# A change to a kernel

A Trainium2 kernel in raw Bass. Each change is traced through the code before it is run; then its result is given, and at the end why.

## The inputs

From the reference program:

~~~python
kernel_name = 'mk_flamingo_gated_d2_seqx_r4_5cc3b9'
~~~

The reference program's inputs, by name, type and shape:

~~~text
x: float32 [2, 1024, 256]
ctx_1024: float32 [2, 77, 256]
fside_Bx16xSxS2_0: float32 [2, 16, 1024, 77]
mask_BxS2_bf0: bool [2, 77]
g_xattn: float32 [2]
g_ffn: float32 [2]
L0_xattn_wq: float32 [256, 256]
L0_xattn_bq: float32 [256]
L0_xattn_wk: float32 [256, 256]
L0_xattn_bk: float32 [256]
L0_xattn_wv: float32 [256, 256]
L0_xattn_bv: float32 [256]
L0_xattn_wo: float32 [256, 256]
L0_xattn_bo: float32 [256]
L0_ffn_gate_w: float32 [8, 256]
L0_ffn_gate_b: float32 [8]
L0_ffn_expert_bias: float32 [8]
L0_ffn_w1: float32 [8, 256, 1024]
L0_ffn_b1: float32 [8, 1024]
L0_ffn_w2: float32 [8, 1024, 256]
L0_ffn_b2: float32 [8, 256]
L1_xattn_Wq: float32 [256, 256]
L1_xattn_bq: float32 [256]
L1_xattn_Wk: float32 [256, 256]
L1_xattn_bk: float32 [256]
L1_xattn_Wv: float32 [256, 256]
L1_xattn_bv: float32 [256]
L1_xattn_Wo: float32 [256, 256]
L1_xattn_bo: float32 [256]
L1_ffn_w_freq_real: float32 [256, 256]
L1_ffn_w_freq_imag: float32 [256, 256]
L1_ffn_bias: float32 [256]
~~~

## The kernel

This version passes the check below. Parts that the changes do not touch are left out, as marked.

~~~python
from contextlib import ExitStack
import concourse.bass as bass
from concourse import mybir
ALU = mybir.AluOpType
ACT = mybir.ActivationFunctionType
AX_X = mybir.AxisListType.X
F32 = mybir.dt.float32
U32 = mybir.dt.uint32
I32 = mybir.dt.int32
U8 = mybir.dt.uint8
P = 128
B, S, D = 2, 1024, 256
KEYS = 77
HEADS, HD = 16, 16
NJ = S // P
NT = B * NJ
DC = D // P
QH = 4
QK = QH * KEYS
UH = 8
UK = UH * KEYS
NW = 5
TW = -(-UK // NW)
UP = NW * TW
WH = 3
HV = HD + 1
FIRST_HEAD = [min(w * TW // KEYS, UH - WH) for w in range(NW)]
NE, FF = 8, 1024
# ... lines 29 to 32 left out
LAG_POST = 9
# ... lines 34 to 45 left out
def flamingo_kernel(nc, a, out):
    with ExitStack() as ctx:
        def sb(name, shape, dt=F32):
            return ctx.enter_context(nc.sbuf_tensor(name, shape, dt))
        def sem(name):
            return ctx.enter_context(nc.semaphore(name))
# ... lines 52 to 54 left out
        wide = sb("wide", [P, B * HEADS * NJ * KEYS])
        x_sb = sb("x_sb", [P, NT, D])
        s_sb = sb("s_sb", [P, 4, UP])
# ... lines 58 to 61 left out
        on_sb = sb("on_sb", [P, B, D])
        oT_sb = sb("oT_sb", [P, B, DC, P])
        b2t_sb = sb("b2t_sb", [P, D])
        kbd = sb("kbd", [P, DC, B, QH, KEYS])
        vblk = sb("vblk", [P, B, NW, DC, WH, HV])
# ... lines 67 to 71 left out
        mx_sb = sb("mx_sb", [P, 4, 8])
        rs_sb = sb("rs_sb", [P, HEADS])
        no_key = sb("no_key", [P, NT])
        in_st, in_mv = sb("in_st", [P, B, 6]), sb("in_mv", [P, B, 2])
        in_ve, in_rs = sb("in_ve", [P, B]), sb("in_rs", [P, B])
        po_st, po_mv = sb("po_st", [P, B, 6]), sb("po_mv", [P, B, 2])
        po_ve, po_rs = sb("po_ve", [P, B]), sb("po_rs", [P, B])
        mean_all, rstd_all = sb("mean_all", [P, NT]), sb("rstd_all", [P, NT])
        logit = sb("logit", [P, NT, NE])
        power = sb("power", [P, 2])
        cols = sb("cols", [P, 8])
        tg = sb("tg", [P, 4])
        b1T = sb("b1T", [P, NE * FC])
        gwT = sb("gwT", [P, DC, NE])
        gb = sb("gb", [P, 2, NE])
        slot_u = sb("slot_u", [P, NT], U32)
        tile_e = sb("tile_e", [P, MT + 1], I32)
        last_w1 = (NE - 1) * DC * FF
        pen = w1_sb[:, last_w1:last_w1 + B * NJ * KEYS].rearrange("p (b j k) -> p b j k", b=B, j=NJ)
# ... lines 91 to 95 left out
        causal = w1_sb[:, st0 + 3072:st0 + 3072 + NJ * KEYS].rearrange("p (j k) -> p j k", j=NJ)
        padraw = w1_sb[:, st0 + 3712:st0 + 3712 + 64].bitcast(U8)[:, 0:B * KEYS].rearrange("p (b k) -> p b k", b=B)
        padrow = w1_sb[:, st0 + 3776:st0 + 3776 + B * KEYS].rearrange("p (b k) -> p b k", b=B)
        PAIR = B * HEADS * 2 * KEYS
        w2_sb = wide[:, 0:NE * FC * D]
        XN0 = NJ // 2 * PAIR - NT * D
        xn_all = wide[:, XN0:XN0 + NT * D].rearrange("p (t d) -> p t d", d=D)
        y_all = xn_all
        wk1, wv1 = mat(wide, (NE - 1) * FC * D), mat(wide, (NE - 1) * FC * D + 512)
        flat = s_sb[:, :, :].rearrange("p a c -> p (a c)")
        ptf = pt_sb[:, :, :].rearrange("p a c -> p (a c)")
        ctx_at = 4 * UP - B * D
        ctx_sb = flat[0:KEYS, ctx_at:ctx_at + B * D].rearrange("p (b d) -> p b d", b=B)
# ... lines 109 to 111 left out
        ctxT = ptf[:, 0:DC * B * CTX_COPIES * KEYS].rearrange("p (cb n) -> p cb n", cb=DC * B)
        kb_at = DC * B * CTX_COPIES * KEYS
        kb_sb = ptf[:, kb_at:kb_at + DC * B * KEYS].rearrange("p (c n) -> p c n", c=DC)
        wfr = on_sb[:, :, :]
# ... lines 116 to 122 left out
        s_pad = s_sb[:, :, UK:UP]
# ... lines 124 to 126 left out
        score_ps = ctx.enter_context(nc.psum_tensor("score_ps", [P, 2, 512], F32))
        pt_ps = ctx.enter_context(nc.psum_tensor("pt_ps", [P, 2, 512], F32))
        o_ps = ctx.enter_context(nc.psum_tensor("o_ps", [P, B, 512], F32))
        in_ps = ctx.enter_context(nc.psum_tensor("in_ps", [P, 512], F32))
        out_ps = ctx.enter_context(nc.psum_tensor("out_ps", [P, 512], F32))
# ... lines 132 to 136 left out
        x_in = [sem("x_in0"), sem("x_in1")]
        raw_in = [sem(f"raw_in{i}") for i in range(4)]
        bias_in = [sem(f"bias_in{i}") for i in range(NJ // 2)]
# ... lines 140 to 145 left out
        pads_ready, pen_made, pen_done = sem("pads_ready"), sem("pen_made"), sem("pen_done")
# ... lines 147 to 151 left out
        names = ("ctx_T ctx_ev k_done kbd_ready v_done v_ready in_st in_mv in_ve in_rs scored s_taken maxed "
                 "exp_done pt_done pt_ev pv_done rs_ready on_done oT_done oT_ev wo_done resid po_st po_mv "
                 "po_ve po_rs po_xn po_T po_ev po_done po_read xn_done xnT_done xnT_ev q_done q_ev xb_done").split()
        L = [{n: sem(f"{n}_{l}") for n in names} for l in range(2)]
        subbed, in_x, fb_done = sem("subbed"), sem("in_x"), sem("fb_done")
# ... lines 157 to 162 left out
        gathered = [sem(f"gathered{i}") for i in range(NJ)]
        y_ready, x_out = sem("y_ready"), sem("x_out")
        def wait(eng, s, value):
            if not isinstance(value, int) or value > 0:
                eng.wait_ge(s, value)
        def unit_on(j, k, back=0):
            return not isinstance(j, int) or 0 <= 4 * j + k - back < UNITS
        def tile_on(j, m):
            return not isinstance(j, int) or 0 <= m < NT
        def attention_steps(eng, body):
# ... lines 173 to 182 stand in the diff
        x_v = a["x"].rearrange("b (p j) d -> p b j d", j=NJ)
        out_v = out.rearrange("b (p j) d -> p b j d", j=NJ)
        bias_v = a["fside_Bx16xSxS2_0"].rearrange("b h (p j) k -> b p h (j k)", j=NJ)
        ctx_v = a["ctx_1024"].rearrange("b k d -> k b d")
        def bcast(row):
            return row.rearrange("(o n) -> o n", o=1).to_broadcast([P, row.shape[0]])
        def bias_heads(j, b, h0, n):
            at = (j // 2) * PAIR + b * HEADS * 2 * KEYS + h0 * 2 * KEYS
            v = wide[:, bass.ds(at, n * 2 * KEYS)].rearrange("p (h i k) -> p h i k", h=n, i=2)
            return v[:, :, bass.ds(j % 2, 1), :]
        def ptT(w):
            return pt_ps[0:TW, w // 4, w % 4 * P:(w % 4 + 1) * P]
        def at_most_tiles(j, count):
            return min(count, NT) if isinstance(j, int) else count
        block = ctx.enter_context(nc.Block())
        @block.sync
        def _(sp):
# ... lines 200 to 203 left out
            def load_bias(i):
                for b in range(B):
                    at = i * PAIR + b * HEADS * 2 * KEYS
                    sp.dma_start(wide[:, at:at + HEADS * 2 * KEYS].rearrange("p (h n) -> p h n", h=HEADS),
                                 bias_v[b, :, :, 2 * i * KEYS:2 * (i + 1) * KEYS]).then_inc(bias_in[i], 16)
            load_raw(0)
            load_raw(1)
            for i in range(2):
                part = slice(0, 2) if i == 0 else slice(2, NJ)
                for b in range(B):
                    xb = x_sb[:, b * NJ:(b + 1) * NJ, :]
                    sp.dma_start(xb[:, part, :], x_v[:, b, part, :]).then_inc(x_in[i], 16)
# ... lines 216 to 222 left out
            for i in range(2, NJ // 2):
# ... lines 224 to 231 left out
            sp.dma_start(xs_dram.rearrange("(r p) d -> p r d", p=P),
                         zero_sb.unsqueeze(1).to_broadcast([P, MT, D])).then_inc(zeroed, 16)
# ... lines 234 to 236 left out
            sp.wait_ge(L[0]["k_done"], 1)
            sp.wait_ge(L[0]["v_done"], B)
# ... lines 239 to 241 left out
            for i in range(NJ // 2):
                sp.wait_ge(bias_in[i], 16 * B)
                sp.sem_inc(bias_ready, 1)
            for e in range(NE - 1):
                last_pair = ((e + 1) * FC * D - 1) // PAIR
                sp.wait_ge(L[0]["s_taken"], 8 * (last_pair + 1))
                load_w2(e, w2_in)
            sp.wait_ge(L[0]["s_taken"], UNITS)
            sp.dma_start(wk1, a["L1_xattn_Wk"].rearrange("(c p) n -> p c n", c=DC)).then_inc(l1w_in, 16)
            sp.dma_start(wv1, a["L1_xattn_Wv"].rearrange("(c p) n -> p c n", c=DC)).then_inc(l1w_in, 16)
            sp.wait_ge(L[0]["pt_done"], UNITS)
# ... lines 253 to 255 left out
            sp.wait_ge(L[0]["wo_done"], NT)
# ... lines 257 to 260 left out
            sp.wait_ge(L[0]["po_done"], NT)
# ... lines 262 to 264 left out
            sp.wait_ge(L[1]["k_done"], 1)
            sp.wait_ge(L[1]["v_done"], B)
            sp.wait_ge(scattered, 16 * NT)
            def load_xs(t):
                wait(sp, xsT_done, t)
                sp.dma_start(xs_sb, xs_dram[bass.ds(t * P, P), :]).then_inc(xs_in, 16)
# ... lines 271 to 274 left out
            with sp.Fori(2, MT) as t:
                load_xs(t)
            for i in range(NJ):
                sp.wait_ge(gathered[i], 16 * B)
                sp.sem_inc(y_ready, B)
            with sp.Fori(0, NJ) as j:
                for b in range(B):
                    sp.wait_ge(L[1]["po_read"], 2 * j + b + 1)
                    sp.dma_start(out_v[:, b, bass.ds(j, 1), :], x_sb[:, bass.ds(b * NJ + j, 1), :]).then_inc(x_out, 16)
            sp.wait_ge(x_out, 16 * NT)
        @block.tensor
        def _(pe):
            def prepare(l):
                s = L[l]
                wk, wv = (wkT, wvT) if l == 0 else (wk1, wv1)
                pe.wait_ge(ctx_in if l == 0 else ctx1_in, 16)
                for c in range(DC):
                    for b in range(B):
                        at = (c * B + b) * KEYS
                        t = nc.tensor.transpose(score_ps[:, 1, at:at + KEYS], ctx_sb[:, b, c * P:(c + 1) * P],
                                                ident[0:KEYS, 0:KEYS])
# ... lines 296 to 301 left out
                for oc in range(DC):
                    for ic in range(DC):
                        t = nc.tensor.matmul(score_ps[:, 0, oc * B * KEYS:(oc + 1) * B * KEYS],
                                             wk[:, ic, oc * P:(oc + 1) * P], ctxT[:, ic * B:(ic + 1) * B, 0:KEYS],
# ... lines 306 to 324 left out
            def attend(l):
                s = L[l]
                def transpose_x(m, b):
                    pe.wait_ge(s["xn_done"], m + 1)
                    wait(pe, s["q_ev"], m)
# ... lines 330 to 346 left out
                if l == 0:
                    pe.wait_ge(s["kbd_ready"], QH)
                def step(j, k):
                    if unit_on(j, k):
# ... lines 351 to 353 left out
                        wait(pe, s["s_taken"], 4 * j + k)
# ... lines 355 to 359 left out
                        t.then_inc(s["scored"], 1)
                    if k % 2 == 0:
                        m, b = 2 * j + k // 2 - 3, (k // 2 + 1) % 2
                        if tile_on(j, m):
                            pe.wait_ge(s["on_done"], m + 1)
                            wait(pe, s["resid"], m)
# ... lines 366 to 370 left out
                            t.then_inc(s["oT_done"], 1)
# ... lines 372 to 374 left out
                    if unit_on(j, k, LAG_T):
                        k2 = (k - LAG_T) % 4
                        pe.wait_ge(s["exp_done"], 4 * j + k - LAG_T + 1)
                        wait(pe, s["pt_ev"], 4 * j + k - LAG_T)
                        for w in range(NW):
                            t = nc.tensor.transpose(ptT(w), s_sb[:, k2, w * TW:(w + 1) * TW], ident)
                        t.then_inc(s["pt_done"], 1)
                    if k % 2 == 0:
                        m = 2 * j + (k - LAG_POST - 1) // 2
                        if tile_on(j, m):
# ... lines 385 to 391 left out
                            t.then_inc(s["po_done"], 1)
                        m = 2 * j + k // 2 - 3
                        if tile_on(j, m):
# ... lines 395 to 399 left out
                            t.then_inc(s["wo_done"], 1)
                    if unit_on(j, k, LAG_V):
# ... lines 402 to 405 left out
                        if c == 0:
                            wait(pe, s["on_done"], 2 * j + (k - LAG_V) // 2 - 1)
# ... lines 408 to 415 left out
                        t.then_inc(s["pv_done"], 1)
                    if k % 2 == 1:
                        m = 2 * j + (k - LAG_POST) // 2
                        if tile_on(j, m):
                            pe.wait_ge(s["po_xn"], m + 1)
                            wait(pe, s["po_read"], m)
                            pe.wait_ge(s["resid"], at_most_tiles(j, m + 2))
# ... lines 423 to 479 left out
            pe.wait_ge(L[1]["kbd_ready"], QH)
            pe.wait_ge(L[1]["v_ready"], B * DC)
            def turn_xs(t):
                pe.wait_ge(xs_in, 16 * (t + 1))
                wait(pe, xsT_ev, t)
# ... lines 485 to 489 left out
            def hidden(t, e):
                pe.wait_ge(xsT_ev, t + 1)
                wait(pe, h_ev_a, t)
                wait(pe, h_ev_v, t)
# ... lines 494 to 499 left out
            def turn_h(t):
                pe.wait_ge(h_ev_a, t + 1)
                pe.wait_ge(h_ev_v, t + 1)
                wait(pe, hT_ev_a, t)
                wait(pe, hT_ev_v, t)
# ... lines 505 to 508 left out
            def outputs(t, e):
                pe.wait_ge(hT_ev_a, t + 1)
                pe.wait_ge(hT_ev_v, t + 1)
                wait(pe, y_ev, t)
# ... lines 513 to 535 left out
        def _(act):
            def copy(out_, in_, s):
                nc.scalar.activation(out_, in_, ACT.Copy).then_inc(s, 1)
            def attend(l):
                s = L[l]
                def keep_xT(m):
                    act.wait_ge(s["xnT_done"], m + 1)
                    wait(act, s["q_done"], m)
                    copy(xnT_sb[:, :, :].rearrange("p c t -> p (c t)"), in_ps[:, 0:D], s["xnT_ev"])
                def keep_q(m, b):
                    act.wait_ge(s["q_done"], m + 1)
                    wait(act, s["scored"], 2 * m - 2)
# ... lines 548 to 552 left out
                def step(j, k):
                    if k % 2 == 0:
# ... lines 555 to 558 left out
                        if tile_on(j, m):
                            act.wait_ge(s["oT_done"], m + 1)
                            copy(oT_sb[:, b, :, :].rearrange("p c t -> p (c t)"), out_ps[:, 0:D], s["oT_ev"])
                    else:
                        m = 2 * j + (k - 1) // 2 + 1
                        if tile_on(j, m):
                            keep_q(m, ((k - 1) // 2 + 1) % 2)
                    if unit_on(j, k, 1):
                        kk = (k - 1) % 4
                        act.wait_ge(subbed if l == 0 else s["s_taken"], 4 * j + k)
                        nc.scalar.activation(s_sb[:, kk, 0:UK], s_sb[:, kk, 0:UK], ACT.Exp).then_inc(s["exp_done"], 1)
                    if unit_on(j, k, 2):
                        act.wait_ge(s["pt_done"], 4 * j + k - 1)
                        wait(act, s["pv_done"], 4 * j + k - 3)
                        copy(pt_sb[0:TW, k % 2, :], pt_ps[0:TW, :, :].rearrange("p a n -> p (a n)")[:, 0:NW * P],
                             s["pt_ev"])
                    if k % 2 == 1:
                        m = 2 * j + (k - LAG_POST) // 2
                        if tile_on(j, m):
                            act.wait_ge(s["po_T"], m + 1)
                            wait(act, s["po_done"], m)
                            copy(po_xT.rearrange("p c t -> p (c t)"), out_ps[:, 0:D], s["po_ev"])
                attention_steps(act, step)
# ... lines 582 to 585 left out
            act.dma_start(causal, a["c_all"][:, C_CAUSAL:C_ALL].rearrange("p (j k) -> p j k", j=NJ)).then_inc(pad_in, 16)
# ... lines 587 to 589 left out
            act.dma_start(tg[:, 0:4:2], bcast(a["g_xattn"]), allow_slow_non_contiguous=True).then_inc(row_in, 16)
            act.dma_start(tg[:, 1:4:2], bcast(a["g_ffn"]), allow_slow_non_contiguous=True).then_inc(row_in, 16)
            for i, n in enumerate(("L0_xattn_bo", "L1_xattn_bo", "L1_ffn_bias")):
                act.dma_start(rows[:, i + 1, :], bcast(a[n])).then_inc(row_in, 16)
            for i in range(2):
                n = ("L0_ffn_gate_b", "L0_ffn_expert_bias")[i]
                act.dma_start(gb[:, i, :], bcast(a[n])).then_inc(gb_in, 16)
# ... lines 597 to 599 left out
            def keep_weights(first, last):
                for i in range(first, last):
                    act.wait_ge(wT_done, i + 1)
                    dst = (wkT, wq_sb[:, :, :], wvT, wo_sb[:, :, :])[i]
                    copy(dst.rearrange("p c n -> p (c n)"), (in_ps if i % 2 == 0 else out_ps)[:, :], wT_ev)
            def keep_context(l):
                s = L[l]
                act.wait_ge(s["ctx_T"], 1)
                for r in range(CTX_COPIES):
                    i = nc.scalar.activation(ctxT[:, :, r * KEYS:(r + 1) * KEYS],
                                             score_ps[:, 1, 0:DC * B * KEYS].rearrange("p (c k) -> p c k", c=DC * B),
# ... lines 611 to 616 left out
            nc.scalar.activation(tg[:, :], tg[:, :], ACT.Tanh).then_inc(tg_ready, 1)
            act.wait_ge(sm_done, 1)
            copy(gwT[:, :, :].rearrange("p c e -> p (c e)"), o_ps[:, 0, 0:DC * NE], sm_ev)
            copy(b1T[:, :], o_ps[:, 0, DC * NE:DC * NE + NE * FC], sm_ev)
# ... lines 621 to 623 left out
            copy(arT.rearrange("p b n -> p (b n)"), score_ps[:, 0, :], ar_ev)
            copy(aiT.rearrange("p b n -> p (b n)"), score_ps[:, 1, :], ar_ev)
# ... lines 626 to 629 left out
            def keep_xs(t):
                act.wait_ge(xsT_done, t + 1)
                wait(act, h_done, t)
                copy(xsT_sb[:, :, :].rearrange("p c t -> p (c t)"), in_ps[:, 0:D], xsT_ev)
            def keep_h(t):
                act.wait_ge(h_done, t + 1)
                wait(act, hT_done, t)
                copy(h_sb[:, 0:512], score_ps[:, 0, :], h_ev_a)
            def relu_h(t):
                e = act.value_load(tile_e[0:1, bass.ds(t, 1)], min_val=0, max_val=NE - 1)
                act.wait_ge(hT_done, t + 1)
                wait(act, y_done, t)
                for f in range(4):
                    i = nc.scalar.activation(hT_sb[:, f, :], pt_ps[:, 0, f * P:(f + 1) * P], ACT.Relu,
                                             bias=b1T[:, bass.ds(e * FC + f, 1)])
                i.then_inc(hT_ev_a, 1)
            act.wait_ge(slots, 2)
            act.wait_ge(L[1]["kbd_ready"], QH)
            act.wait_ge(L[1]["v_ready"], B * DC)
# ... lines 649 to 655 left out
            with act.Fori(1, MT - 2) as t:
# ... lines 657 to 664 left out
        def _(pool):
            def scatter(t):
                pool.wait_ge(xna_done, t + 1)
                nc.gpsimd.indirect_dma_start(out=xs_dram, out_offset=bass.IndirectOffsetOnAxis(slot_u[:, t:t + 1], 0),
                                             in_=xn_all[:, t, :], in_offset=None).then_inc(scattered, 16)
            def gather(m):
                t = m % B * NJ + m // B
                nc.gpsimd.indirect_dma_start(out=y_all[:, t, :], out_offset=None, in_=ys_dram,
                                             in_offset=bass.IndirectOffsetOnAxis(slot_u[:, t:t + 1], 0)
                                             ).then_inc(gathered[m // B], 16)
            def make_rstd(s, m, b, mv_, ve, rs, done, name):
                pool.wait_ge(s[name + "_mv"], m + 1)
                wait(pool, s[done], m - 1)
                nc.gpsimd.tensor_tensor(ve[:, b:b + 1], mv_[:, b, 1:2], power[:, 1:2], ALU.add).then_inc(s[name + "_ve"], 1)
                pool.wait_ge(s[name + "_ve"], m + 1)
                nc.gpsimd.tensor_tensor(rs[:, b:b + 1], ve[:, b:b + 1], power[:, 0:1], ALU.pow).then_inc(s[name + "_rs"], 1)
            def rstd_in(s, m, b):
                make_rstd(s, m, b, in_mv, in_ve, in_rs, "xn_done", "in")
            nc.gpsimd.memset(power[:, 0:1], -0.5)
            nc.gpsimd.memset(power[:, 1:2], EPS).then_inc(power_ready, 1)
            nc.gpsimd.memset(zero_sb, 0.0).then_inc(zero_ready, 1)
            pool.wait_ge(pad_in, 16 * 2)
            nc.gpsimd.tensor_copy(padrow, padraw).then_inc(pads_read, 1)
            pool.wait_ge(pads_read, 1)
            for b in range(B):
                i = nc.gpsimd.tensor_tensor(pen[:, b, :, :], causal,
# ... lines 691 to 698 stand in the diff
                v = bias_heads(j, b, c * UH, UH)[:, :, 0, :]
                nc.gpsimd.tensor_tensor(v, v, pen[:, b, bass.ds(j, 1), :].to_broadcast([P, UH, KEYS]),
                                        ALU.add).then_inc(pen_done, 1)
            def attend(l):
                s = L[l]
                def add_bo(j, b, m):
                    pool.wait_ge(s["xn_done"], m + 1)
                    xt = x_sb[:, bass.ds(b * NJ + j, 1), :]
                    nc.gpsimd.tensor_tensor(xt, xt, rows[:, 1 + l:2 + l, :], ALU.add).then_inc(s["xb_done"], 1)
                pool.wait_ge(rows_ready, 3)
                add_bo(0, 0, 0)
                add_bo(0, 1, 1)
                def step(j, k):
                    if l == 1 and isinstance(j, int):
# ... lines 713 to 723 stand in the diff
                            if l == 0:
                                jm = j + (k - 7) // 4
                                pool.wait_ge(s["po_rs"], m + 1)
                                nc.gpsimd.tensor_copy(mean_all[:, bass.ds(b * NJ + jm, 1)], po_mv[:, b, 0:1])
                                nc.gpsimd.tensor_copy(rstd_all[:, bass.ds(b * NJ + jm, 1)],
                                                      po_rs[:, b:b + 1]).then_inc(kept, 1)
                    if l == 0 and unit_on(j, k):
                        pool.wait_ge(s["maxed"], 4 * j + k + 1)
# ... lines 732 to 737 stand in the diff
                            add_bo(j + 1, b, m)
                        m, b = 2 * j + (k - LAG_POST) // 2, (k - LAG_POST) // 2 % 2
                        if l == 1 and tile_on(j, m):
                            pool.wait_ge(s["po_xn"], m + 1)
                            xt = x_sb[:, bass.ds(b * NJ + j + (k - LAG_POST) // 4, 1), :]
                            nc.gpsimd.tensor_tensor(xt, xt, rows[:, 3:4, :], ALU.add).then_inc(fb_done, 1)
                    if l == 0 and tile_on(j, 2 * j + k // 2 + 2):
                        penalize(j + 1, k // 2, k % 2)
                if l == 0:
                    pool.wait_ge(pen_made, 1)
# ... lines 748 to 750 left out
                    pool.wait_ge(L[0]["ctx_T"], 1)
# ... lines 752 to 754 left out
                attention_steps(pool, step)
# ... lines 756 to 758 left out
            for t in range(NT):
                scatter(t)
            def store_y(t):
                pool.wait_ge(y_ev, t + 1)
                pool.dma_start(ys_dram[bass.ds(t * P, P), :], y_sb).then_inc(y_out, 16)
            def load_b2(t):
                e = pool.value_load(tile_e[0:1, bass.ds(t, 1)], min_val=0, max_val=NE - 1)
                pool.dma_start(b2t_sb[:, :], a["L0_ffn_b2"][bass.ds(e, 1), :].to_broadcast([P, D])).then_inc(b2_in, 16)
            pool.wait_ge(L[0]["po_done"], NT)
            load_b2(0)
            with pool.Fori(0, MT - 1) as t:
                store_y(t)
                load_b2(t + 1)
            store_y(MT - 1)
# ... lines 773 to 780 stand in the diff
            steps = [0]
            def link(i):
# ... lines 783 to 801 stand in the diff
                wait(dve, s["xnT_done"], m - 1)
                nc.vector.tensor_scalar(xn_sb[:, b:b + 1, :], x_sb[:, bass.ds(b * NJ + j, 1), :],
                                        in_mv[:, b, 0:1], in_rs[:, b:b + 1],
                                        ALU.subtract, ALU.mult).then_inc(s["xn_done"], 1)
            def prepare(l):
                s = L[l]
                dve.wait_ge(s["k_done"], 1)
                if l == 0:
                    dve.wait_ge(cst_in, 16)
                    dve.wait_ge(col_in, 16 * 2)
                else:
                    dve.wait_ge(col1_in, 16 * 2)
                for c in range(DC):
                    i = nc.vector.tensor_scalar(kb_sb[:, c, :], score_ps[:, 0, c * B * KEYS:(c + 1) * B * KEYS],
                                                cols[:, 4 * l + 2 + c:4 * l + 3 + c], HD ** -0.5, ALU.add, ALU.mult)
                link(i)
                for h in range(QH):
                    nc.vector.tensor_scalar(kbd[:, :, :, h, :].rearrange("p c b k -> p (c b) k"),
                                            kb_sb.rearrange("p c (b k) -> p (c b) k", b=B),
                                            cst[:, C_KM + h:C_KM + h + 1], None, ALU.mult).then_inc(s["kbd_ready"], 1)
            def prepare_values(l):
                s = L[l]
                vmask = cst[0:TW, C_VM:C_VM + NW * WH].rearrange("p (w h) -> p w h", w=NW)
                for b in range(B):
                    dve.wait_ge(s["v_done"], b + 1)
                    for c in range(DC):
                        if l == 0 and c == 0:
                            nc.vector.tensor_copy(vblk[0:TW, b, :, :, :, HD],
                                                  vmask.unsqueeze(2).to_broadcast([TW, NW, DC, WH])
                                                  ).then_inc(s["v_ready"], 1)
                        pv = pt_ps[0:TW, b, 0:NW * DC * WH * HD].rearrange("p (w c h d) -> p w c h d", w=NW, c=DC, h=WH)
                        nc.vector.tensor_tensor(vblk[0:TW, b, :, c, :, 0:HD], pv[:, :, c, :, :],
# ... lines 834 to 844 stand in the diff
                                    ALU.min).then_inc(flags_read, 1)
            dve.wait_ge(flags_read, 1)
            nc.vector.tensor_scalar(pen.rearrange("p b j k -> p (b j k)"), pen.rearrange("p b j k -> p (b j k)"),
                                    MASKED, None, ALU.mult).then_inc(pen_made, 1)
            link(nc.vector.tensor_scalar(no_key[:, :], no_key[:, :], 3e38, 10.0, ALU.mult, ALU.mult))
            link(nc.vector.tensor_scalar(no_key[:, :], no_key[:, :], 0.0, None, ALU.mult))
            dve.wait_ge(tg_ready, 1)
            for i, g in ((1, 0), (2, 2), (3, 3)):
                nc.vector.tensor_scalar(rows[:, i, :], rows[:, i, :], tg[:, g:g + 1], None, ALU.mult
                                        ).then_inc(rows_ready, 1)
            prepare_values(0)
            dve.wait_ge(x_in[1], 16 * B)
            dve.wait_ge(gb_in, 16 * 2)
# ... lines 858 to 953 stand in the diff
                                wait(dve, kept, m)
                            if l == 0 and isinstance(j, int) and m == 0:
                                dve.wait_ge(zeroed, 16)
                            nc.vector.tensor_scalar(po_x.unsqueeze(1), x_sb[:, bass.ds(t, 1), :],
                                                    po_mv[:, b, 0:1], po_rs[:, b:b + 1],
                                                    ALU.subtract, ALU.mult).then_inc(s["po_xn"], 1)
                attention_steps(dve, step)
            attend(0)
            def te(i):
                return rt[:, i, :].rearrange("p (t e) -> p t e", e=NE)
            def et(i):
                return rt[:, i, :].rearrange("p (e t) -> p e t", e=NE)
            def c8(at):
                return cst[:, at:at + NE].unsqueeze(1).to_broadcast([P, NT, NE])
            dve.wait_ge(L[0]["po_read"], NT)
            dve.wait_ge(pen_done, UNITS)
            link(nc.vector.tensor_tensor(te(0), logit[:, :, :], gb[:, 1, :].unsqueeze(1).to_broadcast([P, NT, NE]),
                                         ALU.add))
            top = rt[:, 3, 0:NT]
            link(nc.vector.tensor_reduce(top, te(0), AX_X, ALU.max))
            link(nc.vector.tensor_tensor(te(1), te(0), top.unsqueeze(2).to_broadcast([P, NT, NE]), ALU.is_equal))
            link(nc.vector.tensor_tensor(te(1), te(1), c8(C_RANK), ALU.mult))
            link(nc.vector.tensor_tensor(te(1), te(1), c8(C_LAST), ALU.max))
            link(nc.vector.tensor_reduce(top, te(1), AX_X, ALU.max))
            nc.vector.tensor_tensor(te(2), te(1), top.unsqueeze(2).to_broadcast([P, NT, NE]),
                                    ALU.is_equal).then_inc(hot, 1)
            dve.wait_ge(ranked, 1)
            link(nc.vector.tensor_copy(et(4), o_ps[:, 1, P:2 * P].rearrange("p (t e) -> p e t", e=NE)))
            link(nc.vector.tensor_tensor_scan(rt[:, 5, :], cst[:, C_RESET:C_RESET + P], rt[:, 4, :], 0.0,
                                              ALU.mult, ALU.add))
            link(nc.vector.tensor_tensor(et(6), et(5)[:, :, NT - 1:NT].to_broadcast([P, NE, NT]),
                                         cst[:, C_THR:C_THR + NT].unsqueeze(1).to_broadcast([P, NE, NT]),
                                         ALU.is_gt))
            n_tiles, ends, start = rt[:, 7, 0:NE], rt[:, 7, 16:16 + NE], rt[:, 7, 32:32 + NE]
            link(nc.vector.tensor_reduce(n_tiles, et(6), AX_X, ALU.add))
            link(nc.vector.tensor_tensor_scan(ends, cst[:, C_ONE:C_ONE + NE], n_tiles, 0.0, ALU.mult, ALU.add))
            link(nc.vector.tensor_tensor(start, ends, n_tiles, ALU.subtract))
            link(nc.vector.tensor_scalar(start, start, float(P), None, ALU.mult))
            link(nc.vector.tensor_tensor(rt[:, 5, :], rt[:, 5, :], rt[:, 4, :], ALU.subtract))
            link(nc.vector.tensor_tensor(et(5), et(5), start.unsqueeze(2).to_broadcast([P, NE, NT]), ALU.add))
            link(nc.vector.tensor_tensor(te(8), o_ps[:, 1, 0:P].rearrange("p (t e) -> p t e", e=NE),
                                         rt[:, 5, :].rearrange("p (e t) -> p t e", e=NE), ALU.add))
            link(nc.vector.tensor_tensor(te(8), te(8), te(2), ALU.mult))
            link(nc.vector.tensor_reduce(top, te(8), AX_X, ALU.add))
            link(nc.vector.tensor_copy(slot_u[:, :], top))
            cmp_ = rt[:, 9:11, :].rearrange("p i n -> p (i n)")[:, 0:MT * (NE - 1)].rearrange("p (t e) -> p t e", t=MT)
            link(nc.vector.tensor_tensor(cmp_, cst[:, C_TILE:C_TILE + MT].unsqueeze(2).to_broadcast([P, MT, NE - 1]),
                                         ends[:, 0:NE - 1].unsqueeze(1).to_broadcast([P, MT, NE - 1]), ALU.is_ge))
            link(nc.vector.tensor_reduce(rt[:, 11, 0:MT], cmp_, AX_X, ALU.add))
            nc.vector.tensor_copy(tile_e[:, 0:MT], rt[:, 11, 0:MT]).then_inc(slots, 2)
            dve.wait_ge(kept, NT)
            for t in range(NT):
                nc.vector.tensor_scalar(xn_all[:, t, :], x_sb[:, t, :], mean_all[:, t:t + 1], rstd_all[:, t:t + 1],
                                        ALU.subtract, ALU.mult).then_inc(xna_done, 1)
            prepare(1)
            prepare_values(1)
            def keep_h(t):
                dve.wait_ge(h_done, t + 1)
                wait(dve, hT_done, t)
                nc.vector.tensor_copy(h_sb[:, 512:1024], score_ps[:, 1, :]).then_inc(h_ev_v, 1)
            def relu_h(t):
                e = dve.value_load(tile_e[0:1, bass.ds(t, 1)], min_val=0, max_val=NE - 1)
                dve.wait_ge(hT_done, t + 1)
                wait(dve, y_done, t)
                for f in range(4, FC):
                    i = nc.vector.tensor_scalar(hT_sb[:, f, :], pt_ps[:, 1, (f - 4) * P:(f - 3) * P],
                                                b1T[:, bass.ds(e * FC + f, 1)], 0.0, ALU.add, ALU.max)
                i.then_inc(hT_ev_v, 1)
            def keep_y(t):
                dve.wait_ge(y_done, t + 1)
                dve.wait_ge(b2_in, 16 * (t + 1))
                wait(dve, y_out, 16 * t)
                nc.vector.tensor_tensor(y_sb, o_ps[:, 0, 0:D], b2t_sb[:, :], ALU.add).then_inc(y_ev, 1)
            dve.wait_ge(dft_in, 16 * 5)
            dve.wait_ge(m_done, 1)
            dve.wait_ge(L[1]["ctx_T"], 1)
            keep_h(0)
            relu_h(0)
            keep_h(1)
            keep_y(0)
            with dve.Fori(1, MT - 2) as t:
                relu_h(t)
                keep_h(t + 1)
                keep_y(t)
            relu_h(MT - 2)
            keep_h(MT - 1)
# ... lines 1040 to 1050 stand in the diff
        'L0_xattn_wo', 'L0_xattn_bo', 'L0_ffn_gate_w', 'L0_ffn_gate_b', 'L0_ffn_expert_bias',
        'L0_ffn_w1', 'L0_ffn_b1', 'L0_ffn_w2', 'L0_ffn_b2',
        'L1_xattn_Wq', 'L1_xattn_bq', 'L1_xattn_Wk', 'L1_xattn_bk', 'L1_xattn_Wv', 'L1_xattn_bv',
        'L1_xattn_Wo', 'L1_xattn_bo', 'L1_ffn_w_freq_real', 'L1_ffn_w_freq_imag', 'L1_ffn_bias']
def _constants():
    import numpy as np
    c = np.zeros((P, C_ALL), np.float32)
    p = np.arange(P)
    c[:, C_ID:C_ID + P] = np.eye(P)
    c[:, C_TRI:C_TRI + P] = p[:, None] < p[None, :]
    c[:, C_ONE:C_ONE + P] = 1.0
    c[:, C_KM:C_KM + QH] = (p[:, None] % 64) // HD == np.arange(QH)
    for w in range(NW):
        head = (w * TW + p[:TW, None]) // KEYS
# ... lines 1065 to 1067 left out
    c[:, C_RESET:C_RESET + P] = p % NT != 0
    c[:, C_THR:C_THR + NT] = P * np.arange(NT)
    c[:, C_TILE:C_TILE + MT] = np.arange(MT)
    query = p[:, None, None] * NJ + np.arange(NJ)[None, :, None]
    c[:, C_CAUSAL:C_ALL] = np.where(np.arange(KEYS)[None, None, :] > query, 1.0, 0.0).reshape(P, -1)
# ... lines 1073 to 1091 left out
~~~

## The check

Each version is built for the chip and then run in the instruction-level simulator with its race detector on. The run must end, and the outputs must be finite and agree with the reference within bounds. A version can fail by a data race, a semaphore race, a deadlock, NaN or inf, wrong values, a read of memory that it has not written, or a refusal by the build. The simulator fills memory that was never written with NaN and refuses most reads of bytes that still belong to an earlier tile.

## Change 1, to the kernel above

~~~diff
--- before.py
+++ after.py
@@ -173,10 +173,10 @@
             for j in range(3):
                 for k in range(4):
                     body(j, k)
-            with eng.Fori(3, NJ - 1) as j:
+            with eng.Fori(3, NJ - 2) as j:
                 for k in range(4):
                     body(j, k)
-            for step in range(4 * (NJ - 1), 2 * (NT - 1) + LAG_POST + 3):
+            for step in range(4 * (NJ - 2), 2 * (NT - 1) + LAG_POST + 3):
                 body(step // 4, step % 4)
         ident = cst[:, C_ID:C_ID + P]
         W = dict(q=a["L0_xattn_wq"], k=a["L0_xattn_wk"], v=a["L0_xattn_wv"], o=a["L0_xattn_wo"])
@@ -691,8 +691,8 @@
                                             padrow[:, b, :].unsqueeze(1).to_broadcast([P, NJ, KEYS]), ALU.add)
             i.then_inc(flags_made, 1)
             pool.wait_ge(power_ready, 1)
-            rstd_in(L[0], 0, 0)
-            rstd_in(L[0], 1, 1)
+            for m in range(3):
+                rstd_in(L[0], m, m % B)
             def penalize(j, b, c):
                 if c == 0:
                     pool.wait_ge(bias_ready, j // 2 + 1)
@@ -713,11 +713,7 @@
                         for m in range(GATHERED_FIRST + 3 * (4 * j + k) // 2, GATHERED_FIRST + 3 * (4 * j + k + 1) // 2):
                             if m < NT:
                                 gather(m)
-                    if k % 2 == 0:
-                        m = 2 * j + k // 2 + 2
-                        if tile_on(j, m):
-                            rstd_in(s, m, k // 2)
-                    else:
+                    if k % 2 == 1:
                         m, b = 2 * j + (k - 7) // 2, (k - 7) // 2 % 2
                         if tile_on(j, m):
                             make_rstd(s, m, b, po_mv, po_ve, po_rs, "po_xn", "po")
@@ -732,6 +728,10 @@
                         v = s_sb[:, k, 0:UK].rearrange("p (h k) -> p h k", h=UH)
                         nc.gpsimd.tensor_tensor(v, v, mx_sb[:, k, :].unsqueeze(2).to_broadcast([P, UH, KEYS]),
                                                 ALU.subtract).then_inc(subbed, 1)
+                    if k % 2 == 0:
+                        m = 2 * j + k // 2 + 3
+                        if tile_on(j, m):
+                            rstd_in(s, m, (k // 2 + 1) % 2)
                     if k % 2 == 1:
                         m, b = 2 * j + (k - 1) // 2 + 2, k // 2
                         if tile_on(j, m):
@@ -773,8 +773,8 @@
             pool.wait_ge(y_out, 16 * MT)
             for m in range(GATHERED_FIRST):
                 gather(m)
-            rstd_in(L[1], 0, 0)
-            rstd_in(L[1], 1, 1)
+            for m in range(3):
+                rstd_in(L[1], m, m % B)
             attend(1)
         @block.vector
         def _(dve):
@@ -783,19 +783,27 @@
                 steps[0] += 1
                 i.then_inc(dve_step, 1)
                 dve.wait_ge(dve_step, steps[0])
-            def stats_in(l, j, b, m):
-                s = L[l]
+            def add_y(j, b, m):
                 xt = x_sb[:, bass.ds(b * NJ + j, 1), :]
-                if l == 1:
-                    dve.wait_ge(y_ready, m + 1)
-                    nc.vector.scalar_tensor_tensor(out=xt, in0=y_all[:, bass.ds(b * NJ + j, 1), :], scalar=tg[:, 1:2],
-                                                   in1=xt, op0=ALU.mult, op1=ALU.add).then_inc(in_x, 1)
-                    dve.wait_ge(x_in[1], 16 * B)
-                    dve.wait_ge(in_x, m + 1)
-                nc.vector.bn_stats(in_st[:, b, :], xt).then_inc(s["in_st"], 1)
+                dve.wait_ge(y_ready, m + 1)
+                nc.vector.scalar_tensor_tensor(out=xt, in0=y_all[:, bass.ds(b * NJ + j, 1), :], scalar=tg[:, 1:2],
+                                               in1=xt, op0=ALU.mult, op1=ALU.add).then_inc(in_x, 1)
+                dve.wait_ge(in_x, m + 1)
+            def stats_in(s, j, b, m):
+                nc.vector.bn_stats(in_st[:, b, :], x_sb[:, bass.ds(b * NJ + j, 1), :]).then_inc(s["in_st"], 1)
                 dve.wait_ge(s["in_st"], m + 1)
             def aggregate_in(s, b):
                 nc.vector.bn_aggr(in_mv[:, b, :], in_st[:, b, :]).then_inc(s["in_mv"], 1)
+            def first_stats(l):
+                for m in range(3):
+                    if l == 1:
+                        add_y(m // B, m % B, m)
+                    stats_in(L[l], m // B, m % B, m)
+                    if m == 2:
+                        norm_x(l, 0, 0, 0)
+                        dve.wait_ge(L[l]["xn_done"], 1)
+                    aggregate_in(L[l], m % B)
+                norm_x(l, 0, 1, 1)
             def norm_x(l, j, b, m):
                 s = L[l]
                 dve.wait_ge(s["in_rs"], m + 1)
@@ -834,11 +842,7 @@
                                                 vmask.unsqueeze(3).to_broadcast([TW, NW, WH, HD]),
                                                 ALU.mult).then_inc(s["v_ready"], 1)
             dve.wait_ge(x_in[0], 16 * B)
-            for b in range(B):
-                stats_in(0, 0, b, b)
-                aggregate_in(L[0], b)
-            norm_x(0, 0, 0, 0)
-            norm_x(0, 0, 1, 1)
+            first_stats(0)
             prepare(0)
             dve.wait_ge(flags_made, 1)
             nc.vector.tensor_reduce(no_key[:, :], pen.rearrange("p b j k -> p (b j) k"), AX_X,
@@ -858,96 +862,100 @@
             def attend(l):
                 s = L[l]
                 dve.wait_ge(pads_ready, l + 1)
+                def leave(j, k):
+                    m, b = 2 * j + (k - 7) // 2, (k - 7) // 2 % 2
+                    if tile_on(j, m):
+                        xt = x_sb[:, bass.ds(b * NJ + j + (k - 7) // 4, 1), :]
+                        dve.wait_ge(s["wo_done"], m + 1)
+                        dve.wait_ge(s["xb_done"], m + 1)
+                        nc.vector.scalar_tensor_tensor(
+                            out=xt, in0=out_ps[:, 0:D].unsqueeze(1), scalar=tg[:, 2 * l:2 * l + 1], in1=xt,
+                            op0=ALU.mult, op1=ALU.add).then_inc(s["resid"], 1)
+                    m, b = 2 * j + (k - 11) // 2, (k - 11) // 2 % 2
+                    if tile_on(j, m):
+                        t = b * NJ + j + (k - 11) // 4
+                        dve.wait_ge(s["po_done"], m + 1)
+                        if l == 0:
+                            nc.vector.tensor_tensor(logit[:, bass.ds(t, 1), :], out_ps[:, D:D + NE].unsqueeze(1),
+                                                    gb[:, 0:1, :], ALU.add).then_inc(s["po_read"], 1)
+                        else:
+                            xt = x_sb[:, bass.ds(t, 1), :]
+                            dve.wait_ge(fb_done, m + 1)
+                            nc.vector.scalar_tensor_tensor(
+                                out=xt, in0=out_ps[:, D:2 * D].unsqueeze(1), scalar=tg[:, 3:4], in1=xt,
+                                op0=ALU.mult, op1=ALU.add).then_inc(s["po_read"], 1)
+                    m, b = 2 * j + (k - 1) // 2 - 2, (k - 1) // 2
+                    if tile_on(j, m):
+                        ov = o_ps[:, b, 0:HEADS * HV].rearrange("p (h e) -> p h e", e=HV)
+                        dve.wait_ge(s["pv_done"], 2 * m + 2)
+                        nc.vector.reciprocal(rs_sb[:, :], ov[:, :, HD]).then_inc(s["rs_ready"], 1)
+                        dve.wait_ge(s["rs_ready"], m + 1)
+                        wait(dve, s["oT_done"], m - 1)
+                        onv = on_sb[:, b, :].rearrange("p (h d) -> p h d", d=HD)
+                        rsv = rs_sb[:, :].unsqueeze(2).to_broadcast([P, HEADS, HD])
+                        if l == 0:
+                            nc.vector.scalar_tensor_tensor(
+                                out=onv, in0=ov[:, :, 0:HD], scalar=no_key[:, bass.ds(b * NJ + j - 1, 1)],
+                                in1=rsv, op0=ALU.add, op1=ALU.mult).then_inc(s["on_done"], 1)
+                        else:
+                            nc.vector.tensor_tensor(onv, ov[:, :, 0:HD], rsv, ALU.mult).then_inc(s["on_done"], 1)
+                def softmax(j, k, part):
+                    c, b = k % 2, k // 2
+                    sv = s_sb[:, k, 0:UK].rearrange("p (q h k) -> p q h k", q=2, h=QH)
+                    pv = score_ps[:, :, 0:QK].rearrange("p q (h k) -> p q h k", h=QH)
+                    mq = mx_sb[:, k, :].rearrange("p (q h) -> p q h", q=2)
+                    if part == 0:
+                        dve.wait_ge(s["scored"], 4 * j + k + 1)
+                    if part == 0 and l == 0:
+                        wait(dve, s["pt_done"], 4 * j + k - 3)
+                        dve.wait_ge(pen_done, 4 * j + k + 1)
+                        nc.vector.tensor_tensor(
+                            sv, pv, bias_heads(j, b, UH * c, UH).rearrange("p (q h) i k -> p q h (i k)", q=2),
+                            ALU.add).then_inc(s["s_taken"], 1)
+                    elif part == 0:
+                        nc.vector.tensor_reduce(mq, pv, AX_X, ALU.max).then_inc(s["maxed"], 1)
+                    elif l == 0:
+                        dve.wait_ge(s["s_taken"], 4 * j + k + 1)
+                        wait(dve, subbed, 4 * j + k - 3)
+                        nc.vector.tensor_reduce(mx_sb[:, k, :], s_sb[:, k, 0:UK].rearrange("p (h k) -> p h k", h=UH),
+                                                AX_X, ALU.max).then_inc(s["maxed"], 1)
+                    else:
+                        dve.wait_ge(s["maxed"], 4 * j + k + 1)
+                        wait(dve, s["pt_done"], 4 * j + k - 3)
+                        nc.vector.tensor_tensor(
+                            sv, pv, mq.unsqueeze(3).to_broadcast([P, 2, QH, KEYS]), ALU.subtract
+                        ).then_inc(s["s_taken"], 1)
                 def step(j, k):
+                    ahead, ahead_b = 2 * j + k // 2 + 3, (k // 2 + 1) % 2
+                    ahead_j = j + 1 + (k // 2 + 1) // 2
+                    after, after_b = 2 * j + (k - 7) // 2, (k - 7) // 2 % 2
+                    if k % 2 == 0 and l == 1 and tile_on(j, ahead):
+                        add_y(ahead_j, ahead_b, ahead)
+                    if k % 2 == 1:
+                        leave(j, k)
+                        if tile_on(j, after):
+                            dve.wait_ge(s["resid"], after + 1)
+                    if unit_on(j, k):
+                        softmax(j, k, 0)
+                    if k % 2 == 0 and tile_on(j, ahead):
+                        stats_in(s, ahead_j, ahead_b, ahead)
+                    if k % 2 == 1 and tile_on(j, after):
+                        nc.vector.bn_stats(po_st[:, after_b, :], x_sb[:, bass.ds(after_b * NJ + j + (k - 7) // 4, 1), :]
+                                           ).then_inc(s["po_st"], 1)
+                        dve.wait_ge(s["po_st"], after + 1)
+                    if unit_on(j, k):
+                        softmax(j, k, 1)
+                    if k % 2 == 0 and tile_on(j, ahead):
+                        aggregate_in(s, ahead_b)
+                    if k % 2 == 1 and tile_on(j, after):
+                        nc.vector.bn_aggr(po_mv[:, after_b, :], po_st[:, after_b, :]).then_inc(s["po_mv"], 1)
                     if k % 2 == 0:
                         m = 2 * j + k // 2 + 2
                         if tile_on(j, m):
-                            stats_in(l, j + 1, k // 2, m)
-                    else:
-                        m, b = 2 * j + (k - 1) // 2 - 2, (k - 1) // 2
-                        if tile_on(j, m):
-                            ov = o_ps[:, b, 0:HEADS * HV].rearrange("p (h e) -> p h e", e=HV)
-                            dve.wait_ge(s["pv_done"], 2 * m + 2)
-                            nc.vector.reciprocal(rs_sb[:, :], ov[:, :, HD]).then_inc(s["rs_ready"], 1)
-                            dve.wait_ge(s["rs_ready"], m + 1)
-                            wait(dve, s["oT_done"], m - 1)
-                            onv = on_sb[:, b, :].rearrange("p (h d) -> p h d", d=HD)
-                            rsv = rs_sb[:, :].unsqueeze(2).to_broadcast([P, HEADS, HD])
-                            if l == 0:
-                                nc.vector.scalar_tensor_tensor(
-                                    out=onv, in0=ov[:, :, 0:HD], scalar=no_key[:, bass.ds(b * NJ + j - 1, 1)],
-                                    in1=rsv, op0=ALU.add, op1=ALU.mult).then_inc(s["on_done"], 1)
-                            else:
-                                nc.vector.tensor_tensor(onv, ov[:, :, 0:HD], rsv, ALU.mult).then_inc(s["on_done"], 1)
-                        m, b = 2 * j + (k - 7) // 2, (k - 7) // 2 % 2
-                        if tile_on(j, m):
-                            t = b * NJ + j + (k - 7) // 4
-                            xt = x_sb[:, bass.ds(t, 1), :]
-                            dve.wait_ge(s["wo_done"], m + 1)
-                            dve.wait_ge(s["xb_done"], m + 1)
-                            nc.vector.scalar_tensor_tensor(
-                                out=xt, in0=out_ps[:, 0:D].unsqueeze(1), scalar=tg[:, 2 * l:2 * l + 1], in1=xt,
-                                op0=ALU.mult, op1=ALU.add).then_inc(s["resid"], 1)
-                        m, b = 2 * j + (k - 11) // 2, (k - 11) // 2 % 2
-                        if tile_on(j, m):
-                            t = b * NJ + j + (k - 11) // 4
-                            dve.wait_ge(s["po_done"], m + 1)
-                            if l == 0:
-                                nc.vector.tensor_tensor(logit[:, bass.ds(t, 1), :], out_ps[:, D:D + NE].unsqueeze(1),
-                                                        gb[:, 0:1, :], ALU.add).then_inc(s["po_read"], 1)
-                            else:
-                                xt = x_sb[:, bass.ds(t, 1), :]
-                                dve.wait_ge(fb_done, m + 1)
-                                nc.vector.scalar_tensor_tensor(
-                                    out=xt, in0=out_ps[:, D:2 * D].unsqueeze(1), scalar=tg[:, 3:4], in1=xt,
-                                    op0=ALU.mult, op1=ALU.add).then_inc(s["po_read"], 1)
-                        m, b = 2 * j + (k - 7) // 2, (k - 7) // 2 % 2
-                        if tile_on(j, m):
-                            xt = x_sb[:, bass.ds(b * NJ + j + (k - 7) // 4, 1), :]
-                            dve.wait_ge(x_in[1], 16 * B)
-                            dve.wait_ge(s["resid"], m + 1)
-                            nc.vector.bn_stats(po_st[:, b, :], xt).then_inc(s["po_st"], 1)
-                            dve.wait_ge(s["po_st"], m + 1)
-                    def aggregate():
-                        if k % 2 == 0 and tile_on(j, 2 * j + k // 2 + 2):
-                            aggregate_in(s, k // 2)
-                        if k % 2 == 1 and tile_on(j, 2 * j + (k - 7) // 2):
-                            b = (k - 7) // 2 % 2
-                            nc.vector.bn_aggr(po_mv[:, b, :], po_st[:, b, :]).then_inc(s["po_mv"], 1)
-                    if not unit_on(j, k):
-                        aggregate()
-                    else:
-                        c, b = k % 2, k // 2
-                        sv = s_sb[:, k, 0:UK].rearrange("p (q h k) -> p q h k", q=2, h=QH)
-                        pv = score_ps[:, :, 0:QK].rearrange("p q (h k) -> p q h k", h=QH)
-                        dve.wait_ge(s["scored"], 4 * j + k + 1)
-                        wait(dve, s["pt_done"], 4 * j + k - 3)
-                        if l == 0:
-                            dve.wait_ge(pen_done, 4 * j + k + 1)
-                            nc.vector.tensor_tensor(
-                                sv, pv, bias_heads(j, b, UH * c, UH).rearrange("p (q h) i k -> p q h (i k)", q=2),
-                                ALU.add).then_inc(s["s_taken"], 1)
-                            aggregate()
-                            dve.wait_ge(s["s_taken"], 4 * j + k + 1)
-                            wait(dve, subbed, 4 * j + k - 3)
-                            nc.vector.tensor_reduce(mx_sb[:, k, :], s_sb[:, k, 0:UK].rearrange("p (h k) -> p h k", h=UH),
-                                                    AX_X, ALU.max).then_inc(s["maxed"], 1)
-                        else:
-                            mq = mx_sb[:, k, :].rearrange("p (q h) -> p q h", q=2)
-                            nc.vector.tensor_reduce(mq, pv, AX_X, ALU.max).then_inc(s["maxed"], 1)
-                            aggregate()
-                            dve.wait_ge(s["maxed"], 4 * j + k + 1)
-                            nc.vector.tensor_tensor(
-                                sv, pv, mq.unsqueeze(3).to_broadcast([P, 2, QH, KEYS]), ALU.subtract
-                            ).then_inc(s["s_taken"], 1)
-                    if k % 2 == 0:
-                        m = 2 * j + k // 2 + 2
-                        if tile_on(j, m):
                             norm_x(l, j + 1, k // 2, m)
-                    else:
-                        m, b = 2 * j + (k - 7) // 2, (k - 7) // 2 % 2
-                        if tile_on(j, m):
-                            t = b * NJ + j + (k - 7) // 4
+                        m, b = 2 * j + (k - 8) // 2, (k - 8) // 2 % 2
+                        if tile_on(j, m):
+                            t = b * NJ + j + (k - 8) // 4
                             dve.wait_ge(s["po_rs"], m + 1)
                             wait(dve, s["po_T"], m)
                             if l == 0:
@@ -1040,11 +1048,7 @@
             keep_y(MT - 2)
             relu_h(MT - 1)
             keep_y(MT - 1)
-            for b in range(B):
-                stats_in(1, 0, b, b)
-                aggregate_in(L[1], b)
-            norm_x(1, 0, 0, 0)
-            norm_x(1, 0, 1, 1)
+            first_stats(1)
             attend(1)
 _INS = ['x', 'ctx_1024', 'fside_Bx16xSxS2_0', 'mask_BxS2_bf0', 'g_xattn', 'g_ffn',
         'L0_xattn_wq', 'L0_xattn_bq', 'L0_xattn_wk', 'L0_xattn_bk', 'L0_xattn_wv', 'L0_xattn_bv',
~~~

### Trace

1. Hunks in order.
- `attention_steps`: the Fori becomes 3..5 and steps 24..41 are unrolled, so j=6 is now an int.
- Pool start, both layers: a third `rstd_in`, on `in_mv/in_ve/in_rs`, `xn_done`.
- Pool `step`: `rstd_in` moves behind the `subbed` subtract, one tile further ahead (m = 2j+k//2+3).
- DVE: `stats_in` splits into `add_y`/`stats_in`; new `first_stats` handles tiles 0..2; two `x_in[1]` waits go.
- DVE `attend`: `leave`, `softmax` parts 0 and 1, statistics between them; `po_xn` moves from step 2m+7 to 2m+8.
- The end calls `first_stats(1)`.

2. Loop bounds. Is tile index 16 reached in the Fori, where `tile_on` is always true? Largest j is 5: k=2 gives ahead = 10+1+3 = 14 and ahead_j = 5+1+1 = 7, so tile 14 (j=7, b=0, ahead_b=(1+1)%2=0). At j=6, k=0: 15, b=1, ahead_j = 7. At j=6, k=2: 16, cut by `0 <= m < NT`. First trip j=0, k=0: 3, b=1, ahead_j=1. Middle j=3, k=2: 10, b=0, ahead_j=5. The old bound (j=6 in the Fori) would have reached 16; the hunk removes that. For m=14, 15 `penalize(j + 1, ...)` at int j=6 gets 7, in range.

3. Startup, layer 0. DVE: stats/aggregate tiles 0 and 1, giving `in_mv`=2; stats tile 2; `norm_x` 0 waits `in_rs`>=1; wait `xn_done`>=1; aggregate tile 2 into slot 0; `norm_x` 1. Pool m=2 waits `in_mv`>=3 and `xn_done`>=1. Does that cross? Pool gives `in_rs` 1 and 2 before blocking on m=2, so DVE proceeds. Tile 2 is j=1,b=0, inside `slice(0, 2)`, covered by `x_in[0]`. Tiles with j>=2 start at step (0,2); `dve.wait_ge(x_in[1], 16 * B)` still stands before `attend(0)`. The two removed waits were therefore repeats.

4. Startup, layer 1. `add_y` for m=2 needs `y_ready`>=3. SP adds B after `gathered[i]` reaches 32, so gathers 2 and 3 must be issued. Pool issues `range(GATHERED_FIRST)` and then blocks in `rstd_in` m=2 until DVE has tile 2. That needs GATHERED_FIRST>=4. Its value is in left-out lines. The old version issued one more gather at step (0,0) (3*1//2=1) before needing the same tile, so it shows only >=3. With 3 there would be a hang; the printed lines do not decide. Later: step (0,2) needs tile 4, gathers up to 5; issued GATHERED_FIRST+4, enough. Step (1,2) needs 8; issued GATHERED_FIRST+10.

5. Slots of two for the input statistics. At even step s with M = 2j+k//2+2, DVE aggregates M+1 into the slot of M-1. Readers of that slot: Pool's add for M-1, finished because `norm_x` M-1 waited `in_rs`; and `norm_x` M-1 itself, issued at step s-2 on the same engine. Between it and the aggregate stands `dve.wait_ge(s["in_st"], m + 1)`, on an instruction later in the Vector queue, which the Trainium skill calls strict FIFO; `norm_x` M-1 is also behind a whole odd step. For Pool, `wait(pool, s["xn_done"], m - 1)` with m=M+1 asks for tile M-1 normalised, so `in_ve` and `in_rs` are free.

6. Read after write. `add_y` is followed by `in_x`; `bn_stats` by `in_st` or `po_st`; `leave` by `resid` >= after+1; part 1 of `softmax` starts with `s_taken` (l=0) or `maxed` (l=1). In l=1 the `pt_done` wait moved to part 1, but still precedes the write of `sv`; part 0 writes only `mx_sb[:, k, :]`, whose reader there is DVE four units before.

7. Pool against DVE. Even step s: Pool waits `maxed` s+1 (layer 0 only) then `in_mv` M+2; DVE produces them in that order, and then comes `norm_x` M needing `in_rs` M+1 from Pool step s-2. At odd s Pool first wants `po_mv`, which DVE makes after `maxed`; DVE's wait `subbed` >= s-3 is older than that. `add_bo` wants `xn_done` from DVE step s-1. No cycle.

8. Later `po_xn`. Tile m at step 2m+8: t with k=0 is j-2, b=0; k=2 gives (-6)//4=-2, b=1, matching m=2j-4, 2j-3. It waits `po_rs` m+1 (Pool step 2m+7) and `po_T` m (PE step 2m+7). PE consumes at step 2m+9. Last: m=15 at step 38, inside 41. `zeroed` for m=0 falls at j=2, an int. `fb_done` for tile m: Pool step 2m+9 after `po_xn`; DVE uses it at 2m+11.

9. Is `po_mv` overwritten under Pool's copy? `bn_aggr` m+1 at step 2m+9 takes the slot of m-1; `po_xn` m at 2m+8 waited `kept` >= m, so tile m-1 was copied. In l=1 `norm` m-1's `po_rs` wait covers the Pool read.

10. `out_ps` is one bank. `leave` keeps residual, then `po_read`; the residual waits `wo_done`, the last PE write of step s-1. PE's `po_xn` transpose at step s waits both `po_read` >= m and `resid` >= m+2, which are exactly DVE step s's accesses. The normalised output `on_done` now comes third; its `pv_done` comes from PE work that does not wait for anything later in that DVE step. PE's wait on `on_done` for the tile of `wo_done` at s-1 is met at DVE step s-2. LAG_V is left out, but PV stands before the `po_xn` wait in PE's step, so order holds.

11. Operands are the same instructions on the same memories, only moved; no new buffers or PSUM access by Pool.

12. Forecast. The only open point is the GATHERED_FIRST count of step 4, a hang if it were 3; no printed line shows that. The riskiest new access, `bn_aggr` into the slot of tile M-1, is closed by the `in_rs` wait of `norm_x` and the `in_st` wait. A pass is expected.

Verdict before the run: it passes the check (chance of passing: 83 in 100).

### Result

The version passed the check.

## Why change 1 passed

A near version deadlocked:

~~~text
DeadlockException: Deadlock detected!
simulate(): machine quiescent with 14 timeline(s) still parked — deadlock:
  The program has branches, so an instruction said to be still to come may never run.
  Core 0: DVE is stuck at I-5128 (FusedRegOps, just before kernel.py:789): y_ready (Sem253) is 16 and must be >= 17. Everything found on this core that adds to it has run; SP I-162 (EventSemaphore) is the last in program order.
  Core 0: ACT is stuck at I-2805 (Activation, kernel.py:569): s_taken_1 (Sem192) is 26 and must be >= 27. DVE I-4680 (TensorTensor, kernel.py:925) adds 1 on each pass of its loop, and DVE is stuck in that loop at I-5128; 7 more instructions would add to it.
[cut]
~~~

From that version to this one:

~~~diff
--- before.py
+++ after.py
@@ -174,8 +174,8 @@
                 for k in range(4):
                     body(j, k)
-            with eng.Fori(3, NJ - 1) as j:
+            with eng.Fori(3, NJ - 2) as j:
                 for k in range(4):
                     body(j, k)
-            for step in range(4 * (NJ - 1), 2 * (NT - 1) + LAG_POST + 3):
+            for step in range(4 * (NJ - 2), 2 * (NT - 1) + LAG_POST + 3):
                 body(step // 4, step % 4)
         ident = cst[:, C_ID:C_ID + P]
~~~

The change works one tile further ahead: DVE and Pool both use `m = 2j + k//2 + 3`. The easiest place to break is the end of the rolled loop. `tile_on` returns true whenever `j` is not an int, so inside `Fori` nothing cuts a tile index of 16. The rule comes from the code: the largest rolled `j` must keep `2*j + 1 + 3` at or below 15, since NT is 16.

With `eng.Fori(3, NJ - 2)`, `j` ends at 5 and the furthest tile is 14. At `j=6` the steps are unrolled, `j` is an int, k=0 takes tile 15, and `0 <= m < NT` drops 16.

The near version differs only in the bounds. Its loop runs `j` to 6, so at `k=2` DVE calls `add_y` for tile 16 and waits `y_ready, m + 1`, which is 17. SP adds B for each of the NJ `gathered` semaphores, 16 in all. The message prints exactly this: y_ready "is 16 and must be >= 17". `s_taken_1` at 26 puts DVE at unit 26, which is `j=6, k=2`. ACT's wait for 27 follows from that.

In layer 0 no such wait stands before the extra tile, so the hang shows only in layer 1.

On a chip. No chip run of this version is shown, and a pass in the simulator leaves that open.

The trace in hindsight. The forecast was right. Step 2 decided it: it found that `tile_on` does not cut inside `Fori`, that `j=5, k=2` gives 14, and that "The old bound (j=6 in the Fori) would have reached 16". Step 4's `y_ready` accounting supplies the wait that the near version could not meet, though the trace did not join the two into 17 against 16.



Step 4 left GATHERED_FIRST open, as its value is in left-out lines. The pass settles that the first gathers suffice for tile 2, so by the printed code it is at least 4. Step 10 leaned on the left-out LAG_V and on unprinted PE lines; the run raised no race or hang there. Step 12 named the `bn_aggr` slot as the riskiest access, while the near version's failure was at the loop bound.

To carry over. When a software-pipelined body is made to look one tile further ahead, recompute the furthest index at the last rolled iteration, where a guard such as `tile_on` is always true, and check it against the final value of the semaphore that the extra tile waits on.
